# A change to a kernel

A Trainium2 kernel in raw Bass. Each change is traced through the code before it is run; then its result is given, and at the end why.

## The inputs

From the reference program:

~~~python
kernel_name = 'mk_perceiver_d1_seqx_r2_e9bed4'
~~~

The reference program's inputs, by name, type and shape:

~~~text
x: float32 [4, 128, 512]
ctx_1024: float32 [4, 2048, 512]
L0_xattn_Wq: float32 [512, 1024]
L0_xattn_bq: float32 [1024]
L0_xattn_Wk: float32 [512, 1024]
L0_xattn_bk: float32 [1024]
L0_xattn_Wv: float32 [512, 1024]
L0_xattn_bv: float32 [1024]
L0_xattn_Wo: float32 [1024, 512]
L0_xattn_bo: float32 [512]
L0_attn_head_mask: float32 [16]
L0_attn_qkv_w: float32 [1536, 512]
L0_attn_qkv_b: float32 [1536]
L0_attn_fc_w: float32 [512, 512]
L0_attn_fc_b: float32 [512]
L0_ffn_sim_matrix: float32 [512, 16]
L0_ffn_gates: float32 [16]
L0_ffn_q_proj: float32 [16, 512, 128]
L0_ffn_k_proj: float32 [16, 512, 128]
L0_ffn_v_proj: float32 [16, 512, 128]
L0_ffn_o_proj: float32 [16, 128, 512]
~~~

## The kernel

This version passes the check below. Parts that the changes do not touch are left out, as marked.

~~~python
import math
from collections import deque, namedtuple
from contextlib import ExitStack
import concourse.bass as bass
from concourse import mybir
F32 = mybir.dt.float32
F32R = mybir.dt.float32r
I32 = mybir.dt.int32
ALU = mybir.AluOpType
ACT = mybir.ActivationFunctionType
AX = mybir.AxisListType
P = 128
BANK = 512
EPS = 1e-5
STAGE_SLOTS = 4
class Shapes:
    def __init__(self, x, ctx, gates):
        self.NB, self.TQ, self.D = x.shape
        self.S = ctx.shape[1] * P
        self.C = self.D // P
        self.E = gates.shape[0]
        self.H, self.HD = 16, 64
        self.HW = self.H * self.HD
        self.NP = self.H // 2
        self.SB = self.S // BANK
        self.NC = self.S // P
        self.HALF = self.NP // 2
# ... lines 28 to 33 left out
class Shared:
    def __init__(self, ctx, nc, Z):
        sb = lambda name, shape, dt=F32: ctx.enter_context(nc.sbuf_tensor(name, shape, dt))
        self.ident = sb("ident", [P, P])
        self.x2 = sb("x2", [P, Z.NB * Z.D])
        self.wv_at = nc.sbuf_base
        self.wv = sb("wv", [P, 2, Z.C, BANK], F32R)
        self.wk = sb("wk", [P, 2, 2, Z.C, P], F32R)
        self.stage = sb("stage", [P, STAGE_SLOTS, Z.D])
        self.gate = sb("gate", [P, 4, Z.E])
        self.stats, self.mv = sb("stats", [P, Z.NB * 6]), sb("mv", [P, Z.NB * 2])
# ... lines 45 to 52 left out
EG = 4
# ... lines 54 to 62 left out
def items_of(names):
    items = []
    for name in names.split():
        kind = name.rstrip("0123456789")
        number = name[len(kind):]
# ... lines 68 to 74 stand in the diff
        self.TOTAL = NB * self.STEPS
        self.LAST = self.TOTAL + 7
        self.HALVES = 2 * NB
        half = self.STEPS // 2
# ... lines 79 to 94 left out
        self.rest += self.experts()
        self.first = []
# ... lines 97 to 103 stand in the diff
                return
            for y in [x[:2] + (r,) for r in range(4)] if x[0] == "sl" else [x]:
                place_one(y)
        ends = {"sx": "xl", "sw": "al", "sh": "hl"}
        at = {x: n for n, x in enumerate(self.rest)}
# ... lines 109 to 118 left out
        for x in self.first:
            if x[0] == "v":
# ... lines 121 to 133 stand in the diff
        self.unit = {x[1:]: n for n, x in enumerate(units)}
        self.rank = {b: n for n, b in enumerate(SELF_ORDER)}
# ... lines 136 to 147 left out
        self.weight_count, self.splits = {}, {t: [] for t in range(self.LAST + 1)}
# ... lines 149 to 160 left out
    def experts(self):
# ... lines 162 to 169 left out
        outs = [("eo", m, b, e) for m in range(12, 16) for pair in (SELF_ORDER[:2], SELF_ORDER[2:]) for e in range(EG) for b in pair]
        for n, x in enumerate(outs):
            rest += [x] + items_of({1: f"ea{SELF_ORDER[3]}", 2: "wt15 wl15"}.get(n, ""))
        return rest
# ... lines 174 to 180 stand in the diff
        at = lambda name, shape, where, dt=F32: nc.alloc_sbuf_tensor_at("t_" + name, shape, dt, offset=where)
        sb = lambda name, shape, dt=F32: ctx.enter_context(nc.sbuf_tensor("t_" + name, shape, dt))
        sem = lambda name: ctx.enter_context(nc.semaphore("t_" + name))
        self.H, self.HD, self.R = 16, SELF_HD, P // SELF_HD
        H, HD, R = self.H, self.HD, self.R
# ... lines 186 to 190 left out
        self.negm, self.sums, self.rinv = sb("negm", [P, 4, R]), sb("sums", [P, 4, R]), sb("rinv", [P, 4, R])
        self.var, self.var2 = sb("var", [P, NB]), sb("var2", [P, NB])
        self.bits, self.near, self.minus = sb("bits", [P, E], I32), sb("near", [P, E]), sb("minus", [P, E])
        self.xT = at("xT", [P, 2, C, NB * P], M.wv_at, F32R)
# ... lines 195 to 209 stand in the diff
            where, small[0] = small[0], small[0] + -(-4 * math.prod(shape[1:]) // 32) * 32
            return at(name, shape, where, dt)
        self.sm, self.sm_split, self.sq = part("sm", [P, C, E]), part("sm_split", [P, C, 2 * E], F32R), part("sq", [P, C, E])
        self.ones, self.cmask, self.rev = part("ones", [P, P]), part("cmask", [P, P]), part("rev", [P, E])
# ... lines 214 to 216 left out
        self.lgs, self.lg0, self.lg = part("lgs", [P, NB, E]), part("lg0", [P, NB, E]), part("lg", [P, NB, E])
        self.g1, self.rw = part("g1", [P, 8, NB]), part("rw", [P, NB, E])
        self.mx, self.nmx = part("mx", [P, NB]), part("nmx", [P, NB])
# ... lines 220 to 230 stand in the diff
        self.tile_in = [sem(f"tile_in{n}") for n in range(3)]
        self.stored = sem("stored")
# ... lines 233 to 235 left out
        self.max_done, self.rinv_done, self.norm_done = sem("max_done"), sem("rinv_done"), sem("norm_done")
# ... lines 237 to 259 left out
        G, NB = self.G, self.Z.NB
# ... lines 261 to 279 left out
        nc, G, kind = self.nc, self.G, item[0]
# ... lines 281 to 295 left out
    def tensor(self, pe, X, item, bank_free):
        nc, G, Z, kind = self.nc, self.G, self.Z, item[0]
        if kind not in self.KINDS:
            return
        C, R, HD, W, E = Z.C, self.R, self.HD, self.W, Z.E
        ident = self.M.ident
# ... lines 302 to 306 left out
        ps, nth = self.bank(item), G.nth[item]
        def passes(out, a, w, terms):
            for n, (i, j, c) in enumerate(terms):
                mm = nc.tensor.matmul(out, a(i, c), w(j, c), start=n == 0, stop=n == len(terms) - 1)
            return mm
        def turn(parts):
            for n, part in enumerate(parts):
                mm = nc.tensor.transpose(ps[:, n * P:(n + 1) * P], part, ident[:])
# ... lines 315 to 320 left out
        elif kind in ("sq", "sk", "sv"):
# ... lines 322 to 337 left out
        elif kind == "sw":
# ... lines 339 to 341 left out
            for g in range(R):
                for r in range(R):
                    mm = nc.tensor.matmul(ps[r * HD:(r + 1) * HD, g * P:(g + 1) * P], self.v[:, k % 2, R * g + r],
# ... lines 345 to 405 left out
        G, R, HD = self.G, self.R, self.HD
# ... lines 407 to 419 left out
        nc, G, Z, kind = self.nc, self.G, self.Z, item[0]
        C, R = Z.C, self.R
# ... lines 422 to 489 left out
        V, columns = self.nc.vector, [slice(n, n + 1) for n in range(x.shape[-1])]
# ... lines 491 to 503 left out
        V, E = self.nc.vector, x.shape[-1]
# ... lines 505 to 511 left out
        nc, G, Z, M, kind = self.nc, self.G, self.Z, self.M, item[0]
        V, C, R, E, NB = nc.vector, Z.C, self.R, Z.E, Z.NB
# ... lines 514 to 541 left out
        elif kind in ("sq", "sk"):
# ... lines 543 to 685 left out
        V, k = self.nc.vector, 2 * item[1]
# ... lines 687 to 697 left out
    def gate_logits(self, dve, item):
        V, E, k = self.nc.vector, self.Z.E, 2 * item[1]
# ... lines 700 to 709 left out
    def gating(self, dve, item):
        V, E = self.nc.vector, self.Z.E
# ... lines 712 to 719 left out
        left, top = lg, []
# ... lines 721 to 740 left out
        V = self.nc.vector
# ... lines 742 to 751 left out
    def use_product(self, dve, item):
        V, G, NB = self.nc.vector, self.G, self.Z.NB
# ... lines 754 to 760 left out
        ps, acc = self.bank(item), self.acc[t]
# ... lines 762 to 769 left out
        if t == 2 and eg == 3:
            dve.wait_ge(self.out["y"], EG * n)
            V.tensor_reduce(self.qkv[:, t, b], acc[:, b].rearrange("p j h -> p h j"), AX.X, ALU.add).then_inc(self.qkv_done, 1)
        elif eg == 3 and n == G.y_last[m]:
            dve.wait_ge(self.out["y"], EG * n)
            V.tensor_reduce(self.qkv[:, t], acc[:].rearrange("p b j h -> p b h j"), AX.X, ALU.add).then_inc(self.qkv_done, 1)
def layer(nc, Z, M, x, ctx_in, Wq, bq, Wk, bk, Wv, bv, Wo, bo, q_s, self_w, qkv_b, fc_b, head_mask, head_maskT, gates,
          sim_matrix, projections, out):
    NB, C, NP, S, SB, NC, D, HD, HALF, HW = Z.NB, Z.C, Z.NP, Z.S, Z.SB, Z.NC, Z.D, Z.HD, Z.HALF, Z.HW
    TOK = NB * P
    SCALE = HD ** -0.5
# ... lines 781 to 789 stand in the diff
        sem = lambda name: ctx.enter_context(nc.semaphore("b_" + name))
        ps = ctx.enter_context(nc.psum_tensor("b_ps", [P, 8, BANK], F32))
        wk, wv, ident = M.wk, M.wv, M.ident
        xs = M.x2[:].rearrange("p (b d) -> p b d", b=NB)
        ctxT = sb("ctxT", [P, 2, C, S], F32R)
# ... lines 795 to 817 stand in the diff
        var, std, rstd = sb("var", [P, NB]), sb("std", [P, NB]), sb("rstd", [P, NB])
        wq = at("wq", [P, C, HW], prob_at)
# ... lines 820 to 832 stand in the diff
        pre_in = [sem(f"pre_in{n}") for n in range(len(PRE))]
        filled = [sem(f"filled{n}") for n in range(STAGE_SLOTS)]
        q_in, q_stored = [sem("q_in0"), sem("q_in1")], [sem("q_stored0"), sem("q_stored1")]
# ... lines 836 to 853 stand in the diff
            if n > 0:
# ... lines 855 to 862 left out
        X = Cross(xs=xs, k_psum=k_psum, pv_done=pv_done, v_psum=v_psum, stats_done=stats_done, chunk_lo=chunk_lo)
# ... lines 864 to 870 left out
        def _(sp):
            def load(item):
# ... lines 873 to 876 left out
                src = {"ctx": lambda: ctx_in[item[1], item[2]] if item[1] < NB else self_w[item[2]], "wk": lambda: Wk[item[1] % NP],
                       "wv": lambda: Wv[item[1] % 2, :, item[2] * BANK:(item[2] + 1) * BANK]}[item[0]]()
                sp.dma_start(M.stage[:, slot], src).then_inc(filled[slot], 16)
# ... lines 880 to 890 stand in the diff
            for b in range(NB):
                sp.dma_start(xs[:, b], x[b]).then_inc(x_in[b], 16)
            for n in range(1, 6):
                load(("ctx", 0, n))
            for c in range(C):
                sp.dma_start(wq[:, c], Wq[:, c]).then_inc(wq_in[c], 16)
            for i in range(2):
                sp.dma_start(raw[C + i], Wk[i]).then_inc(pre_in[C + i], 16)
            for n in range(6, NC):
                load(("ctx", 0, n))
            sp.dma_start(bkT[:], bk.rearrange("(j p) -> p j", p=P), allow_slow_non_contiguous=True).then_inc(bias_in, 16)
            sp.dma_start(bvT[:], bv.rearrange("(j p) -> p j", p=P), allow_slow_non_contiguous=True).then_inc(bias_in, 16)
            sp.wait_ge(pre_lo, len(PRE))
            sp.dma_start(wo[:], Wo[:, :HALF]).then_inc(wo_in, 16)
            for i in range(2):
                load_q(i)
            for item in G.loads:
                if item[0] == "q":
                    load_q(item[1])
                elif item[0] == "wo":
                    k = item[1]
                    sp.wait_ge(o_psum, outs_of(k - 1)[-1] + 1)
                    sp.dma_start(wo[:], Wo[:, k % 2 * HALF:(k % 2 + 1) * HALF]).then_inc(wo_in, 16)
                else:
                    load(item)
            tail.sync(sp, X, projections, fc_b, qkv_b, out)
        @block.gpsimd
        def _(pool):
# ... lines 919 to 924 stand in the diff
                raw_chunk = M.stage[:, G.slot["ctx", b, n]].rearrange("p (c t) -> p c t", c=C)
                nc.gpsimd.tensor_tensor(ctxT[:, 1, :, n * P:(n + 1) * P], raw_chunk,
                                        ctxT[:, 0, :, n * P:(n + 1) * P].bitcast(F32), ALU.subtract).then_inc(clo_odd, 1)
            chunk_rest(0, 1)
            chunk_rest(0, 3)
# ... lines 930 to 938 stand in the diff
                nc.gpsimd.tensor_tensor(xs[:, b], xs[:, b], bo_b[:], ALU.add).then_inc(xbo_done, 1)
            for t in range(LAST + 1):
                for item in G.splits[t]:
# ... lines 942 to 944 left out
                    else:
                        pool.wait_ge(whi_done, G.weight_count[item])
                        source, hi, lo = weight_parts(Z, M, item, M.stage[:, G.slot[item]])
                        nc.gpsimd.tensor_tensor(lo, source, hi.bitcast(F32), ALU.subtract).then_inc(wlo_done, 1)
# ... lines 949 to 955 stand in the diff
        def _(pe):
            def bank_free(item):
                old = G.earlier[item]
                if old is None:
# ... lines 960 to 974 stand in the diff
                    pe.wait_ge(tail.out[kind], G.nth[old] * (EG if kind == "y" else 1))
            def value_chunk(item):
# ... lines 977 to 983 left out
                for m, (a, w, k) in enumerate(terms):
                    mm = nc.tensor.matmul(ps[:, G.bank[item]], ctxT[:, a, k, n * P:(n + 1) * P], wv[:, w, k],
                                          start=m == 0, stop=m == len(terms) - 1)
                mm.then_inc(v_psum, 1)
            def out_product(item):
                _, b, first, last = item
                bank_free(item)
                pe.wait_ge(wo_in, 16 * (2 * b + first // HALF + 1))
                pe.wait_ge(attn_done, NP * b + last)
                for i in range(first, last):
                    mm = nc.tensor.matmul(ps[:, G.bank[item]], attnT[:, i], wo[:, i % HALF], start=i == first, stop=i == last - 1)
                mm.then_inc(o_psum, 1)
            def keys(t):
# ... lines 997 to 1003 left out
                for m, (a, w, k) in enumerate(terms):
                    mm = nc.tensor.matmul(ps[:, G.bank["k", t]], wk[:, i % 2, w, k], ctxT[:, a, k, s * BANK:(s + 1) * BANK],
                                          start=m == 0, stop=m == len(terms) - 1)
                mm.then_inc(k_psum, 1)
            def scores(t):
# ... lines 1009 to 1055 stand in the diff
                elif item[0] == "x":
                    for b in range(NB):
                        pe.wait_ge(ln[5], b + 1)
                        for c in range(C):
                            mm = nc.tensor.transpose(ps[:, SCB + b, c * P:(c + 1) * P], xn[:, b, c * P:(c + 1) * P], ident[:])
                        mm.then_inc(xT_psum, 1)
                else:
                    j = item[1]
                    if j == 0:
# ... lines 1065 to 1071 stand in the diff
                                              xlo[:, :, c * P:(c + 1) * P] if a else xhi[:, c].rearrange("p (b t) -> p b t", b=NB),
# ... lines 1073 to 1085 stand in the diff
                for item in G.products[t]:
                    if item[0] == "v":
                        value_chunk(item)
                    elif item[0] == "o":
# ... lines 1090 to 1095 stand in the diff
        def _(act):
            def split_hi(item):
                slot = G.slot[item]
                act.wait_ge(filled[slot], G.filled[item])
                if item[0] == "ctx":
                    _, b, n = item
                    if b > 0:
                        act.wait_ge(k_psum, STEPS * b - SB + n // SB + 1)
# ... lines 1104 to 1107 left out
                if item[0] == "wk":
                    act.wait_ge(k_psum, SB * (item[1] - 1))
# ... lines 1110 to 1112 left out
                nc.scalar.copy(hi, source).then_inc(whi_done, 1)
# ... lines 1114 to 1132 left out
            for item in G.first:
# ... lines 1134 to 1144 left out
                elif item[0] == "v" and item[2] + 4 < NC and item[2] not in (2, 3):
                    split_hi(("ctx", 0, item[2] + 4))
                elif item[0] == "q":
# ... lines 1148 to 1179 stand in the diff
                if t < TOTAL:
                    i = t // SB
# ... lines 1182 to 1189 stand in the diff
                    tail.scalar(act, X, item)
            for item in G.rest:
                tail.scalar(act, X, item)
        @block.vector
        def _(dve):
            def chunk_rest(b, n):
                dve.wait_ge(chi_done, NC * b + n + 1)
# ... lines 1197 to 1202 stand in the diff
                nc.vector.tensor_tensor(lo, source, hi.bitcast(F32), ALU.subtract).then_inc(pre_lo, 1)
            def query_rest(j):
                dve.wait_ge(wq_hi, j + 1)
                nc.vector.tensor_tensor(wq_parts[:, j % 2, 1], wq[:, :, j * P:(j + 1) * P], wq_parts[:, j % 2, 0].bitcast(F32),
                                        ALU.subtract).then_inc(wq_lo, 1)
            def value_out(item):
                _, h, n = item
                dve.wait_ge(v_psum, NC * h + n + 1)
                if h > 0:
                    dve.wait_ge(pv_done, (HALF * h - 1) * ROUNDS + n // 2 + 1)
                nc.vector.tensor_copy(V[:, n], ps[:, G.bank[item]]).then_inc(v_out, 1)
            def residual(item):
                _, b, first, last = item
# ... lines 1216 to 1219 left out
                nc.vector.tensor_tensor(xs[:, b], ps[:, G.bank[item]], xs[:, b], ALU.add).then_inc(o_out, 1)
# ... lines 1221 to 1238 left out
            nc.vector.reciprocal(rstd[:], std[:]).then_inc(ln[4], 1)
            dve.wait_ge(ln[4], 1)
            for b in range(NB):
                nc.vector.tensor_scalar(xn[:, b], xs[:, b], mv[:, b, 0:1], rstd[:, b:b + 1],
                                        ALU.subtract, ALU.mult).then_inc(ln[5], 1)
            dve.wait_ge(bq_in, 16)
            for item in G.first:
# ... lines 1246 to 1249 left out
                elif item[0] == "x":
                    for b in range(NB):
                        dve.wait_ge(xhi_done, b + 1)
                        nc.vector.tensor_tensor(xlo[:, b].rearrange("p (c t) -> p c t", c=C), ps[:, SCB + b].rearrange("p (c t) -> p c t", c=C),
                                                xhi[:, :, b * P:(b + 1) * P].bitcast(F32), ALU.subtract).then_inc(xT_done, 1)
                    for j in range(2):
                        query_rest(j)
                    for n in range(C, len(PRE)):
                        pre_rest(n)
# ... lines 1259 to 1278 stand in the diff
                    if i == 0:
                        dve.wait_ge(xbo_done, NB)
                    if i >= NP and i % HALF == 0:
                        old = [n for n, x in enumerate(G.outs) if x[1] == i // NP - 1 and x[3] <= i % NP + HALF]
# ... lines 1283 to 1328 stand in the diff
                    elif item[0] == "o":
                        residual(item)
# ... lines 1331 to 1334 left out
def laid_out(inputs):
    import numpy as np
    a = {name: np.asarray(value) for name, value in inputs.items()}
    x, ctx = a["x"], a["ctx_1024"]
    NB, _, D = x.shape
    S, C = ctx.shape[1], D // P
    HW = a["L0_xattn_Wq"].shape[1]
    E = a["L0_ffn_gates"].shape[0]
    qkv = a["L0_attn_qkv_w"].reshape(16, 3, D // 16, D)
# ... lines 1344 to 1360 left out
    for n, w in zip("qkv", proj):
        out[f"{n}_proj"] = w.reshape(E // 4, 4, C, P, P).transpose(0, 2, 3, 1, 4).reshape(E // 4, C, P, 4 * P)
    return {name: np.ascontiguousarray(value) for name, value in out.items()}
def perceiver_layer(nc, out, x, ctx, Wq, bq, Wk, bk, Wv, bv, Wo, bo, head_mask, head_maskT, self_w, qkv_b, fc_b,
# ... lines 1365 to 1371 stand in the diff
        layer(nc, Z, M, x, ctx, Wq, bq, Wk, bk, Wv, bv, Wo, bo, q_s, self_w, qkv_b, fc_b, head_mask, head_maskT, gates,
              sim_matrix, projections, out)
# ... lines 1374 to 1385 left out
~~~

## The check

Each version is built for the chip and then run in the instruction-level simulator with its race detector on. The run must end, and the outputs must be finite and agree with the reference within bounds. A version can fail by a data race, a semaphore race, a deadlock, NaN or inf, wrong values, a read of memory that it has not written, or a refusal by the build. The simulator fills memory that was never written with NaN and refuses most reads of bytes that still belong to an earlier tile.

## Change 1, to the kernel above

~~~diff
--- before.py
+++ after.py
@@ -68,7 +68,7 @@
         items.append((kind, int(number)) if kind in ("wt", "wl") else (kind,) + tuple(int(d) for d in number))
     return items
 class Plan:
-    LAG_EXP, LAG_TURN, LAG_WEIGH = 5, 6, 8
+    LAG_WEIGH, RING = 6, 4
     def __init__(self, Z):
         NB, NC, NP, SB, C = Z.NB, Z.NC, Z.NP, Z.SB, Z.C
         self.STEPS = NP * SB
@@ -97,7 +97,7 @@
         for item in "v0 v1 v2 v3 x v4 v5 q0 v6 q1 v7 v8 q2 v9 q3 v10 v11 q4 v12 q5 v13 v14 q6 v15 q7".split():
             self.first.append(("v", 0, int(item[1:])) if item[0] == "v" else ("q", int(item[1:])) if item[0] == "q" else ("x",))
         ring = [x for x in self.first if x[0] == "v"]
-        banks, last = deque(range(3)), {}
+        banks, last = deque(range(self.RING)), {}
         self.bank, self.earlier, self.nth, self.unit, counts = {}, {}, {}, {}, {}
         def place(x):
             if x[0] in NO_BANK or x in self.bank:
@@ -121,13 +121,13 @@
                 place(x)
         for t in range(self.LAST + 1):
             if t == self.TOTAL:
-                for bank in (3, 4):
+                for bank in (4, 5):
                     banks.append(bank)
                     last[bank] = ("s", self.TOTAL - 1)
             for x in [("k", t)] * (t < self.TOTAL) + self.products[t]:
                 place(x)
-        banks.extend((5, 6, 7))
-        last.update({5: ("t", 0), 6: ("t", 1), 7: ("a",)})
+        banks.extend((6, 7))
+        last.update({6: ("m",), 7: ("a",)})
         for x in self.rest:
             place(x)
         units = [x for t in self.products for x in self.products[t] if x[0] == "sl"] + [x for x in self.rest if x[0] == "sl"]
@@ -174,7 +174,7 @@
 PRE = [("wv", 0, c) for c in range(4)] + [("wk", 0), ("wk", 1)]
 class Tail:
     KINDS = ("sx", "sq", "sk", "sv", "tq", "tk", "sl", "sp", "sw", "sf", "sh", "sim", "gl", "y", "eq", "es", "ep", "ea", "eo")
-    def __init__(self, ctx, nc, Z, M, G, ps, W, kst_at, prob_at, wo_at, pT_at, v_at):
+    def __init__(self, ctx, nc, Z, M, G, ps, W, unit_at, kst_at, wo_at, spare_at, attn_at, v_at):
         self.nc, self.Z, self.M, self.G, self.ps, self.W = nc, Z, M, G, ps, W
         NB, C, D, E = Z.NB, Z.C, Z.D, Z.E
         KB = 1024
@@ -195,15 +195,15 @@
         self.bias = at("bias", [P, 4, D], wk_at)
         self.hhi = at("hhi", [P, C, NB * P], stage_at, F32R)
         self.hlo = at("hlo", [P, C, NB * P], wo_at, F32R)
-        self.qn, self.kn = at("qn", [P, D], kst_at), at("kn", [P, D], kst_at + 2 * KB)
-        self.qT, self.kT = at("qT", [P, 2, R, P], kst_at + 4 * KB), at("kT", [P, 2, R, P], kst_at + 8 * KB)
-        self.v, self.vb = at("v", [P, 2, H, HD], kst_at + 12 * KB), at("vb", [P, H, HD], kst_at + 16 * KB)
-        self.prob = ([at(f"prob{n}", [P, R, P], kst_at + (18 + 2 * n) * KB) for n in range(4)]
-                     + [at(f"prob{n}", [P, R, P], pT_at + 2 * (n - 4) * KB) for n in range(4, 6)])
-        self.pT = at("pT", [P, 2 * R, R, P], prob_at + 16 * KB)
-        self.ao = at("ao", [P, 2, C, P], pT_at + 4 * KB, F32R)
-        self.xn2 = at("xn2", [P, D], pT_at + 8 * KB)
-        self.g = at("g", [P, 16, NB, E], pT_at + 12 * KB)
+        self.qT, self.kT = at("qT", [P, 2, R, P], unit_at[0]), at("kT", [P, 2, R, P], unit_at[0] + 4 * KB)
+        self.qn, self.kn = at("qn", [P, D], unit_at[1]), at("kn", [P, D], unit_at[1] + 2 * KB)
+        self.v, self.vb = at("v", [P, 2, H, HD], unit_at[1] + 4 * KB), at("vb", [P, H, HD], kst_at)
+        self.prob = ([at(f"prob{n}", [P, R, P], unit_at[4] + 2 * n * KB) for n in range(4)]
+                     + [at("prob4", [P, R, P], kst_at + 2 * KB), at("prob5", [P, R, P], spare_at)])
+        self.pT = at("pT", [P, 2 * R, R, P], unit_at[2])
+        self.xn2 = at("xn2", [P, D], spare_at + 2 * KB)
+        self.ao = at("ao", [P, 2, C, P], spare_at + 4 * KB, F32R)
+        self.g = at("g", [P, 16, NB, E], attn_at)
         self.raw = at("raw", [P, 3, C, BANK], v_at)
         small = [v_at + 24 * KB]
         def part(name, shape, dt=F32):
@@ -220,11 +220,11 @@
         self.esums, self.erinv = part("esums", [P, NB]), part("erinv", [P, NB])
         assert small[0] <= v_at + 32 * KB
         self.acc = [at("acc0", [P, NB, EG, P], M.wv_at), at("acc1", [P, NB, EG, P], M.wv_at + 8 * KB),
-                    at("acc2", [P, NB, EG, P], prob_at + 16 * KB)]
-        self.qkv = at("qkv", [P, 3, NB, P], kst_at)
-        self.eqT = at("eqT", [P, 2, NB * P], kst_at + 6 * KB)
-        self.eprob, self.eprobT = at("eprob", [P, NB, P], kst_at + 10 * KB), at("eprobT", [P, NB, P], kst_at + 12 * KB)
-        self.eao = at("eao", [P, 2, NB, P], kst_at + 14 * KB, F32R)
+                    at("acc2", [P, NB, EG, P], unit_at[2])]
+        self.qkv = at("qkv", [P, 3, NB, P], unit_at[0])
+        self.eprob, self.eprobT = at("eprob", [P, NB, P], unit_at[0] + 6 * KB), at("eprobT", [P, NB, P], unit_at[4])
+        self.eqT = at("eqT", [P, 2, NB * P], unit_at[1])
+        self.eao = at("eao", [P, 2, NB, P], unit_at[1] + 4 * KB, F32R)
         self.psum = {k: sem(k + "_psum") for k in self.KINDS}
         self.out = {k: sem(k + "_out") for k in self.KINDS}
         self.hm_in, self.sim_in, self.bias_in, self.gate_in = sem("hm_in"), sem("sim_in"), sem("bias_in"), sem("gate_in")
@@ -781,9 +781,8 @@
     ROUNDS = 2 * SB
     G = Plan(Z)
     TOTAL, LAST, STEPS = G.TOTAL, G.LAST, G.STEPS
-    SCB, TB, OB = 3, 5, 7
-    QBUFS = 2
-    SLOTS = 6
+    SCB, MB, OB = 4, 6, 7
+    QBUFS, UNITS, UC = 2, 5, 8
     with ExitStack() as ctx:
         sb = lambda name, shape, dt=F32: ctx.enter_context(nc.sbuf_tensor("b_" + name, shape, dt))
         at = lambda name, shape, where, dt=F32: nc.alloc_sbuf_tensor_at("b_" + name, shape, dt, offset=where)
@@ -795,23 +794,21 @@
         V_at = nc.sbuf_base
         V = sb("V", [P, NC, BANK])
         kst_at = nc.sbuf_base
-        kst = sb("kst", [P, 2, 2, BANK], F32R)
-        q = sb("q", [P, 2, 2, P], F32R)
+        kst = sb("kst", [P, 2, BANK])
+        q = sb("q", [P, 2, P])
         prob_at = nc.sbuf_base
-        prob = sb("prob", [P, 2, 2, S])
+        prob = sb("prob", [P, UNITS, 2, UC, P])
+        unit_at = [prob_at + 8 * UC * P * n for n in range(UNITS)]
         wo_at = nc.sbuf_base
         wo = sb("wo", [P, HALF, D])
-        pT_at = nc.sbuf_base
-        pT = sb("pT", [P, SLOTS, 4, P])
+        spare_at = nc.sbuf_base
+        mx, sm = sb("mx", [P, 2, 2, P]), sb("sm", [P, 2, 2, P])
+        spare = sb("spare", [P, 2, BANK])
         attn_at = nc.sbuf_base
         attnT = sb("attnT", [P, NP, P])
         bqT, bkT, bvT = sb("bqT", [P, NP]), sb("bkT", [P, NP]), sb("bvT", [P, NP])
-        mx = sb("mx", [P, 2, 2, SB])
-        mt = sb("mt", [P, 2])
-        negm = sb("negm", [P, 2, 2])
-        sums = sb("sums", [P, 2, 2, SB])
-        total = sb("total", [P, 2])
-        rinv = sb("rinv", [P, 2, 2])
+        tops = sb("tops", [P, 2, 2])
+        ones = sb("ones", [P, HD])
         rb = sb("rb", [P, P])
         scaled = sb("scaled", [P, P])
         stats, mv = sb("stats", [P, NB, 6]), sb("mv", [P, NB, 2])
@@ -820,13 +817,12 @@
         xn = at("xn", [P, NB, D], prob_at + 4 * C * HW)
         xhi = at("xhi", [P, C, TOK], prob_at + 4 * C * HW + 4 * NB * D, F32R)
         xlo = at("xlo", [P, NB, D], prob_at + 4 * C * HW, F32R)
-        wq_parts = at("wq_parts", [P, 2, 2, C, P], kst_at, F32R)
+        wq_parts = at("wq_parts", [P, 2, 2, C, P], unit_at[4], F32R)
         raw_v = at("raw_v", [P, C, BANK], wo_at)
-        raw_k = at("raw_k", [P, 2, BANK], pT_at + 16 * QBUFS * TOK // 2)
+        raw_k = at("raw_k", [P, 2, BANK], spare_at + 16 * BANK // 2)
         bo_b = at("bo_b", [P, D], attn_at)
         raw = [raw_v[:, c] for c in range(C)] + [raw_k[:, i] for i in range(2)]
-        qhi = at("qhi", [P, QBUFS, TOK], pT_at, F32R)
-        qlo = at("qlo", [P, QBUFS, TOK], pT_at + 4 * QBUFS * TOK, F32R)
+        q_out = at("q_out", [P, QBUFS, TOK], spare_at)
         id_ready, bq_in, bo_in, bias_in, wo_in = sem("id_ready"), sem("bq_in"), sem("bo_in"), sem("bias_in"), sem("wo_in")
         x_in = [sem(f"x_in{b}") for b in range(NB)]
         wq_in = [sem(f"wq_in{c}") for c in range(C)]
@@ -836,18 +832,18 @@
         ln = [sem("ln_" + n) for n in LN_STEPS]
         xT_psum, xT_done, xbo_done = sem("xT_psum"), sem("xT_done"), sem("xbo_done")
         xhi_done, wq_hi, wq_lo = sem("xhi_done"), sem("wq_hi"), sem("wq_lo")
-        q_psum, qhi_done, qlo_done = sem("q_psum"), sem("qhi_done"), sem("qlo_done")
+        q_psum, q_done, ones_ready = sem("q_psum"), sem("q_done"), sem("ones_ready")
         pre_hi, pre_lo = sem("pre_hi"), sem("pre_lo")
         whi_done, wlo_done = sem("whi_done"), sem("wlo_done")
         chi_done, clo_even, clo_odd = sem("chi_done"), sem("clo_even"), sem("clo_odd")
-        k_psum, khi_done, klo_done = sem("k_psum"), sem("khi_done"), sem("klo_done")
+        k_psum, k_out = sem("k_psum"), sem("k_out")
         s_psum, s_out = sem("s_psum"), sem("s_out")
         v_psum, v_out, o_psum, o_out = sem("v_psum"), sem("v_out"), sem("o_psum"), sem("o_out")
-        t_psum, te_done, to_done, pv_done = sem("t_psum"), sem("te_done"), sem("to_done"), sem("pv_done")
-        mt_done, negm_done, exp_done = sem("mt_done"), sem("negm_done"), sem("exp_done")
-        total_done, rinv_done = sem("total_done"), sem("rinv_done")
+        top_done, mx_done, turn_psum, m_done = sem("top_done"), sem("mx_done"), sem("turn_psum"), sem("m_done")
+        spread_psum, sub_done, exp_done = sem("spread_psum"), sem("sub_done"), sem("exp_done")
+        sum_done, total_done, pv_done = sem("sum_done"), sem("total_done"), sem("pv_done")
         rb_done, o_free, attn_done, stats_done = sem("rb_done"), sem("o_free"), sem("attn_done"), sem("stats_done")
-        tail = Tail(ctx, nc, Z, M, G, ps, ctxT, kst_at, prob_at, wo_at, pT_at, V_at)
+        tail = Tail(ctx, nc, Z, M, G, ps, ctxT, unit_at, kst_at, wo_at, spare_at, attn_at, V_at)
         block = ctx.enter_context(nc.Block())
         def chunk_lo(eng, b, n):
             eng.wait_ge(clo_even, NC // 2 * b + n // 2 + 1)
@@ -880,11 +876,10 @@
             def load_q(i):
                 b, j = divmod(i, NP)
                 if b == 0:
-                    sp.wait_ge(q_stored[j % QBUFS], 32 * (j // QBUFS + 1))
+                    sp.wait_ge(q_stored[j % QBUFS], 16 * (j // QBUFS + 1))
                 if i >= 2:
                     sp.wait_ge(s_psum, 2 * SB * (i - 1))
-                sp.dma_start(q[:, i % 2].bitcast(F32), q_s[:, j, :, b * P:(b + 1) * P].rearrange("l d t -> d l t")
-                             ).then_inc(q_in[i % 2], 16)
+                sp.dma_start(q[:, i % 2], q_s[j, :, b * P:(b + 1) * P]).then_inc(q_in[i % 2], 16)
             for c in range(C):
                 sp.dma_start(raw[c], Wv[0, :, c * BANK:(c + 1) * BANK]).then_inc(pre_in[c], 16)
             load(("ctx", 0, 0))
@@ -919,6 +914,7 @@
             pool.dma_start(bqT[:], bq.rearrange("(j p) -> p j", p=P), allow_slow_non_contiguous=True).then_inc(bq_in, 16)
             pool.dma_start(bo_b[:], bo.rearrange("(a d) -> a d", a=1).broadcast_to([P, D])).then_inc(bo_in, 16)
             make_identity(nc, pool, ident, id_ready)
+            nc.gpsimd.memset(ones[:], 1.0).then_inc(ones_ready, 1)
             tail.pool_begin(pool, head_mask, head_maskT, gates)
             def chunk_rest(b, n):
                 pool.wait_ge(chi_done, NC * b + n + 1)
@@ -930,9 +926,8 @@
             for j in range(NP):
                 if 2 * j + 5 < NC:
                     chunk_rest(0, 2 * j + 5)
-                pool.wait_ge(qlo_done, j + 1)
-                for l, src in enumerate((qhi, qlo)):
-                    pool.dma_start(q_s[l, j], src[:, j % QBUFS].bitcast(F32)).then_inc(q_stored[j % QBUFS], 16)
+                pool.wait_ge(q_done, j + 1)
+                pool.dma_start(q_s[j], q_out[:, j % QBUFS]).then_inc(q_stored[j % QBUFS], 16)
             pool.wait_ge(bo_in, 16)
             pool.wait_ge(ln[5], NB)
             for b in range(NB):
@@ -949,7 +944,7 @@
                 for item in G.products[t]:
                     tail.pool(pool, X, item, sim_matrix)
             for i in range(QBUFS):
-                pool.wait_ge(q_stored[i], 32 * (NP // QBUFS))
+                pool.wait_ge(q_stored[i], 16 * (NP // QBUFS))
             for item in G.rest:
                 tail.pool(pool, X, item, sim_matrix)
         @block.tensor
@@ -960,15 +955,15 @@
                     return
                 kind = old[0]
                 if kind == "k":
-                    pe.wait_ge(klo_done, old[1] + 1)
+                    pe.wait_ge(k_out, old[1] + 1)
                 elif kind == "v":
                     pe.wait_ge(v_out, NC * old[1] + old[2] + 1)
                 elif kind == "o":
                     pe.wait_ge(o_out, G.outs.index(old) + 1)
                 elif kind == "s":
                     pe.wait_ge(s_out, 2 * TOTAL)
-                elif kind == "t":
-                    pe.wait_ge((te_done, to_done)[old[1]], TOTAL)
+                elif kind == "m":
+                    pe.wait_ge(sub_done, 2 * NB * NP)
                 elif kind == "a":
                     pe.wait_ge(o_free, NB * NP)
                 else:
@@ -1009,47 +1004,48 @@
                 i = t // SB
                 if t % SB == 0:
                     pe.wait_ge(q_in[i % 2], 16 * (i // 2 + 1))
-                if t == 0:
-                    pe.wait_ge(qlo_done, NP)
-                pe.wait_ge(klo_done, t + 1)
+                pe.wait_ge(k_out, t + 1)
                 if t > 0:
                     pe.wait_ge(s_out, 2 * t)
-                for m, (l, a) in enumerate(((0, 0), (1, 0), (0, 1))):
+                for c in range(SB):
                     for h in range(2):
                         rows = slice(h * HD, (h + 1) * HD)
-                        mm = nc.tensor.matmul(ps[:, SCB + h], q[rows, i % 2, l], kst[rows, t % 2, a], start=m == 0, stop=m == 2)
-                        if m == 2:
+                        mm = nc.tensor.matmul(ps[:, SCB + h, c * P:(c + 1) * P], kst[rows, t % 2, c * P:(c + 1) * P], q[rows, i % 2],
+                                              start=True, stop=True)
+                        if c == SB - 1:
                             mm.then_inc(s_psum, 1)
-            def transpose_probs(w):
-                i, s = divmod(w, SB)
-                for half in range(2):
-                    n = 2 * w + half
-                    pe.wait_ge(exp_done, 2 * w + 2)
-                    if n >= 2:
-                        pe.wait_ge((te_done, to_done)[half], w)
-                    for m in range(4):
-                        c, h = 4 * s + 2 * half + m // 2, m % 2
-                        mm = nc.tensor.transpose(ps[:, TB + half, m * P:(m + 1) * P], prob[:, i % 2, h, c * P:(c + 1) * P], ident[:])
-                    mm.then_inc(t_psum, 1)
+            def turn_top(i):
+                pe.wait_ge(mx_done, i + 1)
+                pe.wait_ge(sub_done, 2 * i)
+                for h in range(2):
+                    mm = nc.tensor.transpose(ps[:, MB, h * P:(h + 1) * P], mx[:, 0, h], ident[:])
+                mm.then_inc(turn_psum, 1)
+            def spread_top(i):
+                pe.wait_ge(m_done, i + 1)
+                for h in range(2):
+                    mm = nc.tensor.matmul(ps[:, MB, (2 + h) * P:(3 + h) * P], tops[:, i % 2, h:h + 1].broadcast_to([P, P]), ident[:],
+                                          start=True, stop=True)
+                mm.then_inc(spread_psum, 1)
             def weigh(w):
                 i, s = divmod(w, SB)
+                pe.wait_ge(exp_done, w // 2 + 1)
                 for half in range(2):
                     if s == 0 and half == 0 and i > 0:
                         pe.wait_ge(o_free, i)
                     if s == SB - 1 and half == 1:
-                        pe.wait_ge(rinv_done, i + 1)
+                        pe.wait_ge(total_done, i + 1)
                         for h in range(2):
-                            nc.tensor.matmul(ps[h * HD:(h + 1) * HD, OB, P:2 * P], rinv[:, i % 2, h:h + 1].broadcast_to([P, HD]),
-                                             ident[:], start=False, stop=True, skip_group_check=True)
-                    pe.wait_ge((te_done, to_done)[half], w + 1)
+                            nc.tensor.matmul(ps[h * HD:(h + 1) * HD, OB, P:2 * P], ones[:], sm[:, 0, h],
+                                             start=False, stop=True, skip_group_check=True)
                     pe.wait_ge(v_out, NC * (i // HALF) + 4 * s + 2 * half + 2)
-                    for m in range(4):
-                        c, h = 4 * s + 2 * half + m // 2, m % 2
+                    for k in range(4):
+                        c, h = 4 * s + 2 * half + k // 2, k % 2
                         col = (i % HALF * 2 + h) * HD
-                        mm = nc.tensor.matmul(ps[h * HD:(h + 1) * HD, OB, 0:P], V[:, c, col:col + HD], pT[:, (2 * w + half) % SLOTS, m],
+                        mm = nc.tensor.matmul(ps[h * HD:(h + 1) * HD, OB, 0:P], V[:, c, col:col + HD], prob[:, w // 2 % UNITS, h, c % UC],
                                               start=c == 0, stop=c == NC - 1)
                     mm.then_inc(pv_done, 1)
             pe.wait_ge(id_ready, 2)
+            pe.wait_ge(ones_ready, 1)
             for item in G.first:
                 if item[0] == "v":
                     value_chunk(item)
@@ -1065,7 +1061,7 @@
                         pe.wait_ge(xT_done, NB)
                     pe.wait_ge(wq_lo, j + 1)
                     if j >= 2:
-                        pe.wait_ge(qlo_done, j - 1)
+                        pe.wait_ge(q_done, j - 1)
                     terms = [(w, a, c) for w, a in ((0, 0), (0, 1), (1, 0)) for c in range(C)]
                     for m, (w, a, c) in enumerate(terms):
                         mm = nc.tensor.matmul(ps[:, SCB + j % 2, :TOK], wq_parts[:, j % 2, w, c],
@@ -1073,13 +1069,13 @@
                                               start=m == 0, stop=m == len(terms) - 1)
                     mm.then_inc(q_psum, 1)
             for t in range(LAST + 1):
-                w = t - G.LAG_TURN
+                w, i = t - G.LAG_WEIGH, (t - SB) // SB
                 if t < TOTAL:
                     keys(t)
-                if 0 <= w < TOTAL:
-                    transpose_probs(w)
                 if 1 <= t <= TOTAL:
                     scores(t - 1)
+                if t % SB == 1 and 0 <= i < NB * NP:
+                    turn_top(i)
                 if w >= 2 and w % 2 == 0:
                     weigh(w - 2)
                     weigh(w - 1)
@@ -1090,6 +1086,8 @@
                         out_product(item)
                     else:
                         tail.tensor(pe, X, item, bank_free)
+                if t % SB == 1 and 0 <= i < NB * NP:
+                    spread_top(i)
             for item in G.rest:
                 tail.tensor(pe, X, item, bank_free)
         @block.scalar
@@ -1148,32 +1146,18 @@
                     j = item[1]
                     act.wait_ge(q_psum, j + 1)
                     if j >= QBUFS:
-                        act.wait_ge(q_stored[j % QBUFS], 32 * (j // QBUFS))
-                    nc.scalar.activation(qhi[:, j % QBUFS], ps[:, SCB + j % 2, :TOK], ACT.Identity, bias=bqT[:, j:j + 1]
-                                         ).then_inc(qhi_done, 1)
+                        act.wait_ge(q_stored[j % QBUFS], 16 * (j // QBUFS))
+                    nc.scalar.activation(q_out[:, j % QBUFS], ps[:, SCB + j % 2, :TOK], ACT.Identity, bias=bqT[:, j:j + 1]
+                                         ).then_inc(q_done, 1)
                     if j + 2 < NP:
                         query_weight(j + 2)
             act.wait_ge(bias_in, 32)
             for t in range(LAST + 1):
-                w, e = t - G.LAG_TURN, t - G.LAG_EXP
-                if 0 <= e < TOTAL:
-                    i, s = divmod(e, SB)
-                    if s == 0:
-                        act.wait_ge(negm_done, i + 1)
-                        if i >= 2:
-                            act.wait_ge(rinv_done, i - 1)
-                    for h in range(2):
-                        p = prob[:, i % 2, h, s * BANK:(s + 1) * BANK]
-                        nc.scalar.activation(p, p, ACT.Exp, bias=negm[:, i % 2, h:h + 1], scale=SCALE,
-                                             accum_out=sums[:, i % 2, h, s:s + 1]).then_inc(exp_done, 1)
-                if 0 <= w < TOTAL:
-                    act.wait_ge(t_psum, 2 * w + 1)
-                    if w == 0:
-                        for n in range(QBUFS):
-                            act.wait_ge(q_stored[n], 32 * (NP // QBUFS))
-                    if 2 * w >= SLOTS:
-                        act.wait_ge(pv_done, 2 * w - SLOTS + 1)
-                    nc.scalar.copy(pT[:, 2 * w % SLOTS], ps[:, TB].rearrange("p (m t) -> p m t", m=4)).then_inc(te_done, 1)
+                unit = 2 * ((t - SB) // SB) + t % SB - 2
+                if t % SB >= 2 and 0 <= unit < 2 * NB * NP:
+                    act.wait_ge(sub_done, unit + 1)
+                    p = prob[:, unit % UNITS]
+                    nc.scalar.activation(p, p, ACT.Exp, scale=SCALE).then_inc(exp_done, 1)
                 chunks = [item for item in G.splits[t] if item[0] == "ctx"]
                 for item in chunks[:2]:
                     split_hi(item)
@@ -1182,8 +1166,19 @@
                     act.wait_ge(k_psum, t + 1)
                     if t >= 2:
                         act.wait_ge(s_psum, 2 * (t - 1))
-                    nc.scalar.activation(kst[:, t % 2, 0], ps[:, G.bank["k", t]], ACT.Identity,
-                                         bias=bkT[:, i % NP:i % NP + 1]).then_inc(khi_done, 1)
+                    nc.scalar.activation(kst[:, t % 2], ps[:, G.bank["k", t]], ACT.Identity,
+                                         bias=bkT[:, i % NP:i % NP + 1]).then_inc(k_out, 1)
+                if 1 <= t <= TOTAL:
+                    unit, s = (t - 1) // 2, (t - 1) % 2
+                    act.wait_ge(s_psum, 2 * t)
+                    if t == 1:
+                        act.wait_ge(q_psum, NP)
+                    if s == 0 and unit >= UNITS:
+                        act.wait_ge(pv_done, 4 * (unit - UNITS + 1))
+                        act.wait_ge(sum_done, unit - UNITS + 1)
+                    for h in range(2):
+                        nc.scalar.copy(prob[:, unit % UNITS, h, s * SB:(s + 1) * SB], ps[:, SCB + h].rearrange("p (c t) -> p c t", c=SB)
+                                       ).then_inc(s_out, 1)
                 for item in chunks[2:] + [item for item in G.splits[t] if item[0] != "ctx"]:
                     split_hi(item)
                 for item in G.products[t]:
@@ -1197,6 +1192,10 @@
                 raw_chunk = M.stage[:, G.slot["ctx", b, n]].rearrange("p (c t) -> p c t", c=C)
                 nc.vector.tensor_tensor(ctxT[:, 1, :, n * P:(n + 1) * P], raw_chunk,
                                         ctxT[:, 0, :, n * P:(n + 1) * P].bitcast(F32), ALU.subtract).then_inc(clo_even, 1)
+            def chunk_rests(t):
+                for item in G.splits[t]:
+                    if item[0] == "ctx" and item[2] % 2 == 0:
+                        chunk_rest(item[1], item[2])
             def pre_rest(n):
                 dve.wait_ge(pre_hi, n + 1)
                 source, hi, lo = weight_parts(Z, M, PRE[n], raw[n])
@@ -1259,20 +1258,17 @@
                     chunk_rest(0, 6)
                 else:
                     j = item[1]
-                    dve.wait_ge(qhi_done, j + 1)
-                    nc.vector.scalar_tensor_tensor(qlo[:, j % QBUFS], ps[:, SCB + j % 2, :TOK], bqT[:, j:j + 1],
-                                                   qhi[:, j % QBUFS].bitcast(F32), ALU.add, ALU.subtract).then_inc(qlo_done, 1)
                     if j + 2 < NP:
                         query_rest(j + 2)
             dve.wait_ge(bias_in, 32)
             for t in range(LAST + 1):
-                w, e = t - G.LAG_TURN, t - 1
+                w = t - G.LAG_WEIGH
                 if w > SB and w % SB == 1:
                     i = w // SB - 1
                     dve.wait_ge(pv_done, ROUNDS * (i + 1))
                     if i > 0:
                         dve.wait_ge(attn_done, i)
-                    nc.vector.tensor_copy(rb[:], ps[:, OB, P:2 * P]).then_inc(rb_done, 1)
+                    nc.vector.reciprocal(rb[:], ps[:, OB, P:2 * P]).then_inc(rb_done, 1)
                     dve.wait_ge(rb_done, i + 1)
                     nc.vector.tensor_tensor(scaled[:], ps[:, OB, 0:P], rb[:], ALU.mult).then_inc(o_free, 1)
                     dve.wait_ge(o_free, i + 1)
@@ -1283,46 +1279,43 @@
                         dve.wait_ge(o_psum, old[-1] + 1)
                     nc.vector.tensor_scalar(attnT[:, i % NP], scaled[:], bvT[:, i % NP:i % NP + 1], None, ALU.add
                                             ).then_inc(attn_done, 1)
-                for item in G.splits[t]:
-                    if item[0] == "ctx" and item[2] % 2 == 0:
-                        chunk_rest(item[1], item[2])
-                if 0 <= w < TOTAL:
-                    i, s = divmod(w, SB)
-                    dve.wait_ge(t_psum, 2 * w + 2)
-                    if w == 0:
+                i, r = divmod(t - SB, SB)
+                if r in (0, 3):
+                    chunk_rests(t)
+                over = lambda unit: prob[:, unit % UNITS].rearrange("p h c t -> p h t c")
+                if r == 0 and 0 < i <= NB * NP:
+                    for a in range(2):
+                        dve.wait_ge(exp_done, 2 * i + a - 1)
+                        if i > 1:
+                            dve.wait_ge(pv_done, ROUNDS * (i - 1))
+                        nc.vector.tensor_reduce(sm[:, a], over(2 * i + a - 2), AX.X, ALU.add).then_inc(sum_done, 1)
+                    dve.wait_ge(sum_done, 2 * i)
+                    nc.vector.tensor_tensor(sm[:, 0], sm[:, 0], sm[:, 1], ALU.add).then_inc(total_done, 1)
+                if r == 1 and 0 <= i < NB * NP:
+                    dve.wait_ge(s_out, 8 * (i + 1))
+                    nc.vector.tensor_reduce(mx[:, 1], over(2 * i + 1), AX.X, ALU.max).then_inc(top_done, 1)
+                    dve.wait_ge(top_done, 2 * i + 2)
+                    nc.vector.tensor_tensor(mx[:, 0], mx[:, 0], mx[:, 1], ALU.max).then_inc(mx_done, 1)
+                if r in (1, 2) and not 0 <= i < NB * NP:
+                    chunk_rests(t)
+                if r == 1 and 0 <= i < NB * NP:
+                    chunk_rests(t)
+                    dve.wait_ge(turn_psum, i + 1)
+                    nc.vector.tensor_reduce(tops[:, i % 2], ps[:, MB, :2 * P].rearrange("p (h t) -> p h t", h=2), AX.X, ALU.max
+                                            ).then_inc(m_done, 1)
+                if r == 2 and 0 <= i < NB * NP:
+                    dve.wait_ge(spread_psum, i + 1)
+                    for a in range(2):
+                        p = prob[:, (2 * i + a) % UNITS]
+                        top = ps[:, MB, 2 * P:].rearrange("p (h t) -> p h t", h=2)[:, :, None].broadcast_to([P, 2, UC, P])
+                        nc.vector.tensor_tensor(p, p, top, ALU.subtract).then_inc(sub_done, 1)
+                    chunk_rests(t)
+                if r == 3 and t < TOTAL:
+                    dve.wait_ge(s_out, 8 * (i + 1) + 4)
+                    if i < 0:
                         for n in range(QBUFS):
-                            dve.wait_ge(q_stored[n], 32 * (NP // QBUFS))
-                    if 2 * w >= SLOTS:
-                        dve.wait_ge(pv_done, 2 * w - SLOTS + 2)
-                    nc.vector.tensor_copy(pT[:, (2 * w + 1) % SLOTS], ps[:, TB + 1].rearrange("p (m t) -> p m t", m=4)).then_inc(to_done, 1)
-                    if s == SB - 1:
-                        dve.wait_ge(exp_done, 2 * SB * (i + 1))
-                        nc.vector.tensor_reduce(total[:], sums[:, i % 2], AX.X, ALU.add).then_inc(total_done, 1)
-                        dve.wait_ge(total_done, i + 1)
-                        if i >= 2:
-                            dve.wait_ge(pv_done, ROUNDS * (i - 1))
-                        nc.vector.reciprocal(rinv[:, i % 2], total[:]).then_inc(rinv_done, 1)
-                        dve.wait_ge(rinv_done, i + 1)
-                if 0 <= e < TOTAL:
-                    i, s = divmod(e, SB)
-                    dve.wait_ge(s_psum, 2 * (e + 1))
-                    if i >= 2:
-                        dve.wait_ge(t_psum, ROUNDS * (i - 2) + 2 * (s + 1))
-                    for h in range(2):
-                        nc.vector.tensor_scalar(prob[:, i % 2, h, s * BANK:(s + 1) * BANK], ps[:, SCB + h], 1.0, None,
-                                                ALU.mult, ALU.max, accum_out=mx[:, i % 2, h, s:s + 1]).then_inc(s_out, 1)
-                    if s == SB - 1:
-                        dve.wait_ge(s_out, 2 * (e + 1))
-                        nc.vector.tensor_reduce(mt[:], mx[:, i % 2], AX.X, ALU.max).then_inc(mt_done, 1)
-                        dve.wait_ge(mt_done, i + 1)
-                        nc.vector.tensor_scalar(negm[:, i % 2], mt[:], -SCALE, None, ALU.mult).then_inc(negm_done, 1)
-                        dve.wait_ge(negm_done, i + 1)
-                if t < TOTAL:
-                    i = t // SB
-                    dve.wait_ge(khi_done, t + 1)
-                    nc.vector.scalar_tensor_tensor(kst[:, t % 2, 1], ps[:, G.bank["k", t]],
-                                                   bkT[:, i % NP:i % NP + 1], kst[:, t % 2, 0].bitcast(F32),
-                                                   ALU.add, ALU.subtract).then_inc(klo_done, 1)
+                            dve.wait_ge(q_stored[n], 16 * (NP // QBUFS))
+                    nc.vector.tensor_reduce(mx[:, 0], over(2 * i + 2), AX.X, ALU.max).then_inc(top_done, 1)
                 for item in G.products[t]:
                     if item[0] == "v":
                         value_out(item)
@@ -1365,7 +1358,7 @@
                     sim_matrix, gates, q_proj, k_proj, v_proj, o_proj):
     Z = Shapes(x, ctx, gates)
     scratch = lambda name, shape: nc.dram_tensor(name, shape, F32, kind="Internal").ap()
-    q_s = scratch("q_s", [2, Z.NP, P, Z.NB * P])
+    q_s = scratch("q_s", [Z.NP, P, Z.NB * P])
     projections = (q_proj, k_proj, v_proj, o_proj)
     with ExitStack() as outer:
         M = Shared(outer, nc, Z)
~~~

### Trace

1. Hunks in order.
 - Plan: `LAG_WEIGH, RING = 6, 4`; value/key ring becomes banks 0-3, score banks 4, 5, then 6 (`("m",)`) and 7 (`("a",)`) join.
 - Tail: new base addresses for qT, kT, qn, kn, v, vb, prob, pT, xn2, ao, g, acc2, qkv, eqT, eprob, eprobT, eao.
 - Layer: `SCB, MB, OB = 4, 6, 7`, `UNITS, UC = 5, 8`; kst, q and prob reshaped; mx, sm, spare, tops, ones added; query scratch becomes one fp32 copy.
 - Semaphores: k_out, q_done, top_done, mx_done, turn_psum, m_done, spread_psum, sub_done, sum_done, total_done, ones_ready come in.
 - Sync, Pool: one query DMA per j; memset of ones.
 - PE: scores transposed (keys on partitions), turn_top, spread_top; transpose_probs gone.
 - ScalarE: score copy and exp per unit. VectorE: max, subtract, sum, reciprocal.

2. Sizes. v0..v15 give NC=16, S=2048, SB=4; C=4, D=512, NP=8, NB=4, so TOTAL=128, LAST=135, ROUNDS=8. The x transposes use `ps[:, SCB + b]`, banks 4..7, which just fits eight banks. Ring bank 3 is no longer touched by x or q. SBUF: kst 4 KiB, q 1, prob 40, mx+sm+spare 8 replace 8+2+32+12, so the total does not grow.

3. Overlays at the start. A unit is 2·8·128·4 = 8 KiB, as `unit_at` says. wq (16 KiB) covers units 0-1, xn/xlo unit 2, xhi unit 3, wq_parts unit 4. Can a score copy overwrite them? ScalarE waits `q_psum, NP` before its first copy, after the last query product read them; the wq readers precede wq_lo, on which PE waited. q_out covers mx and sm; the first mx write, at t=3, waits `q_stored[n], 16 * (NP // QBUFS)` = 64, four DMAs each. raw_k lies in spare. Closed.

4. Score banks at first use. `pe.wait_ge(qlo_done, NP)` is gone. q7 is read by ScalarE from bank 5; may scores(0) overwrite it? q_in proves only j=0 stored. But scores(0) waits k_out 1, raised by a ScalarE activation issued after q7's. The Trainium skill's PSUM page calls ScalarE's queue strict FIFO, and this one datapath completes its stream in order, so k_out comes after that read. It is closed by an indirect edge, thinner than the old wait. Banks 6 and 7 are covered by xT_done, itself after xhi_done.

5. Score loop. `kst[rows, t % 2, c*P:...]` is [64,128] stationary, q [64,128] moving; four matmuls fill one bank per head. Row tiles of the two heads target different banks 4 and 5, so the row-tile collision does not arise. Each matmul is start and stop, so clearing bits loses nothing. s_psum rises by 2 per step; ScalarE at t waits 2t and adds 2 to s_out; PE waits 2t before scores(t). kst reuse waits 2(t-1), exactly scores(t-2). The final s_out is 256, matching bank_free for "s".

6. Unit reuse. At t=11 unit 5 takes slot 0: pv_done 4 comes from weigh(0), weigh(1) at PE t=8; sum_done 1 from VectorE t=8. Unit 63 (slot 3, t=127) needs pv_done 236 (w≤117, PE t=126) and sum_done 59 (group 29, VectorE t=124). No cycle, and both readers are covered.

7. Maximum, group 0. t=3: s_out 4, `over(0)` into mx[:,0]. t=5: s_out 8, `over(1)`, top_done 2, then mx_done 1. PE at t=5 transposes into bank 6; VectorE reduces to tops; `spread_top` computes tops.T·ident, giving the query maximum on every partition. Group 31: t=127 (s_out 252), t=129 (256), within LAST. Rewriting mx[:,0] at r==3 follows the turn_psum wait. Next turn_top waits `sub_done, 2 * i`, so bank 6 is not written during a VectorE read; spread waits m_done. tops is read by a PE product whose spread_psum VectorE awaits.

8. Subtract: p in SBUF and `top` in PSUM, one PSUM input, partition plus three free dims with a zero step. The skill describes three 3-D patterns for tensor_tensor, and partitions are not one of those dims. Exp then waits `sub_done, unit + 1`: t=6 unit 0, t=7 unit 1, last unit 63 at t=131. exp ≤ 1 since the maximum is taken over all 2048 keys.

9. Sum. Group 0 at VectorE t=8: exp_done 1, 2; sum_done 2; total_done 1. PE needs total_done 1 in weigh(3) at t=10. Group 31: t=132 against PE t=134. `ones[:]` [128,64] times sm[:,0,h] gives the sum on 64 rows in columns P:2P. With start=False these columns overwrite, because c==0 cleared the bank's bits for the same quadrants. Rewriting sm waits pv_done 8(i-1), reached by PE at t=4i+2, before VectorE t=4i+4. reciprocal and the product are separated by rb_done.

10. Blocking order at r==1. VectorE waits s_out from the previous step, does chunk_rests, then waits turn_psum; PE reaches turn_top after keys(t), scores(t-1). Products follow and may need v_out from the same t, which VectorE gives without awaiting spread_psum until t+1. chunk_rests runs exactly once for each r, negative i included. No loop appears.

11. `LAG_WEIGH` drops from 8 to 6, while the PE weigh times stay: old and new both use w=t-6 and weigh(w-2). Does the plan also place v or o products with it? Those plan lines are left out. Were they to shift two steps earlier, attn_done or pv_done waits could stall; nothing printed shows that.

12. Tail overlays. qT+kT fill unit 0, qn+kn+v unit 1, pT units 2-3, tail prob0-3 unit 4; vb and prob4 fit kst's 4 KiB; ao ends at spare_at+8 KiB; g is still at attn_at, the old pT_at+12 KiB. eprob ends at 8 KiB and eao at 8 KiB. Unit 61 (slot 1) is last weighed at PE t=130, units 62-63 at t=134. The Tail writers' waits and the steps of sq and sv are left out; Cross still hands them pv_done. This stays unproved, not shown wrong.

13. At bank handover, ("m",) waits sub_done 64 = 2·NB·NP and ("a",) o_free 32, both reached by VectorE. Query DMAs count 16 each consistently in sync, ScalarE and Pool.

14. No printed line fails. The riskiest new access is the ScalarE rewrite of a prob slot, closed by `act.wait_ge(pv_done, 4 * (unit - UNITS + 1))` with its sum_done partner. What risk remains is a race in the tail's moved buffers, or a stall from the plan's lag. The forecast is a pass.

Verdict before the run: it passes the check (chance of passing: 69 in 100).

### Result

The version passed the check.

## Why change 1 passed

A near version deadlocked:

~~~text
DeadlockException: Deadlock detected!
simulate(): machine quiescent with 20 timeline(s) still parked — deadlock:
  Core 0: DVE is stuck at I-12623 (TensorReduce, kernel.py:1296): b_s_out (Sem152
~~~

From that version to this one:

~~~diff
--- before.py
+++ after.py
@@ -1075,5 +1075,5 @@
                 if 1 <= t <= TOTAL:
                     scores(t - 1)
-                if t > SB and t % SB == 1:
+                if t % SB == 1 and 0 <= i < NB * NP:
                     turn_top(i)
                 if w >= 2 and w % 2 == 0:
@@ -1087,5 +1087,5 @@
                     else:
                         tail.tensor(pe, X, item, bank_free)
-                if t > SB and t % SB == 1:
+                if t % SB == 1 and 0 <= i < NB * NP:
                     spread_top(i)
             for item in G.rest:
@@ -1154,6 +1154,6 @@
             act.wait_ge(bias_in, 32)
             for t in range(LAST + 1):
-                if t > SB + 1 and t % SB in (2, 3):
-                    unit = 2 * ((t - SB) // SB) + t % SB - 2
+                unit = 2 * ((t - SB) // SB) + t % SB - 2
+                if t % SB >= 2 and 0 <= unit < 2 * NB * NP:
                     act.wait_ge(sub_done, unit + 1)
                     p = prob[:, unit % UNITS]
@@ -1284,5 +1284,5 @@
                     chunk_rests(t)
                 over = lambda unit: prob[:, unit % UNITS].rearrange("p h c t -> p h t c")
-                if r == 0 and i > 0:
+                if r == 0 and 0 < i <= NB * NP:
                     for a in range(2):
                         dve.wait_ge(exp_done, 2 * i + a - 1)
@@ -1292,17 +1292,17 @@
                     dve.wait_ge(sum_done, 2 * i)
                     nc.vector.tensor_tensor(sm[:, 0], sm[:, 0], sm[:, 1], ALU.add).then_inc(total_done, 1)
-                if r == 1 and i >= 0:
+                if r == 1 and 0 <= i < NB * NP:
                     dve.wait_ge(s_out, 8 * (i + 1))
                     nc.vector.tensor_reduce(mx[:, 1], over(2 * i + 1), AX.X, ALU.max).then_inc(top_done, 1)
                     dve.wait_ge(top_done, 2 * i + 2)
                     nc.vector.tensor_tensor(mx[:, 0], mx[:, 0], mx[:, 1], ALU.max).then_inc(mx_done, 1)
-                if r in (1, 2) and i < 0:
+                if r in (1, 2) and not 0 <= i < NB * NP:
                     chunk_rests(t)
-                if r == 1 and i >= 0:
+                if r == 1 and 0 <= i < NB * NP:
                     chunk_rests(t)
                     dve.wait_ge(turn_psum, i + 1)
                     nc.vector.tensor_reduce(tops[:, i % 2], ps[:, MB, :2 * P].rearrange("p (h t) -> p h t", h=2), AX.X, ALU.max
                                             ).then_inc(m_done, 1)
-                if r == 2 and i >= 0:
+                if r == 2 and 0 <= i < NB * NP:
                     dve.wait_ge(spread_psum, i + 1)
                     for a in range(2):
~~~

The code decides this: a wait must not ask for more than its semaphore can ever receive. With `STEPS` = 8·4 and `NB` = 4, `TOTAL` is 128, and the score copies raise `s_out` by 2 per step, to 256 in all. The loop runs on to `LAST` = 135.

At t=129, VectorE has i=31 and waits for 256, which is met. At t=133, r is 1 and i is 32. Without an upper bound it would execute `dve.wait_ge(s_out, 8 * (i + 1))`, which is 264 and unreachable. The near version had `if r == 1 and i >= 0:`. Its message names a DVE TensorReduce stuck on `b_s_out`, which fits the reduction into `mx[:, 1]` behind that wait.

This version has `if r == 1 and 0 <= i < NB * NP:`, so group 31 is the last. The same bound guards the partners. `turn_top(32)` would wait for `mx_done` 33 and `spread_top(32)` for `m_done` 33. ScalarE at t=134 would wait for `sub_done` 65, for a unit 64 that does not exist. A version with only the VectorE guard is not run.

The drain steps still do their work: group 31 is summed at t=132, PE uses `total_done` 32 at t=134, and VectorE finishes `attnT` at t=135.

On a chip. No chip run of this version is shown, and a pass in the simulator leaves that open.

The trace in hindsight. The forecast was right. Step 7 came nearest: it recounted group 31 at t=127 and t=129 with `s_out` 252 and 256, but never tested t=133, where the upper bound matters. Step 10's "No loop appears" does not test it either.

Step 1 is false where it lists `total_done` among the semaphores that come in and `mx` among the buffers added: both names were there before, and `mx` is only reshaped. Step 6 is false in "PE t=126": weigh(116) and weigh(117) run at w=118, so t=124. Step 12 is false in "units 62-63 at t=134": unit 62 is weighed at t=132, and only unit 63 at t=134.

Step 4 rested on a guess that ScalarE completes in order; the skill page gives only a FIFO queue. Steps 11 and 12 rested on left-out lines. The pass settles their doubts for the simulator only.

To carry over. When pipeline stages derive a group index from a loop that runs past the last group to drain, evaluate each guard at every drain step and compare each awaited value with the semaphore's final total.
